# A change to a kernel

A Trainium2 kernel in raw Bass. Each change is traced through the code before it is run; then its result is given, and at the end why.

## The kernel

This version passes the check below. Parts that the changes do not touch are left out, as marked.

~~~python
from collections import deque
from contextlib import ExitStack
import numpy as np
import concourse.bass as bass
from concourse import mybir
ALU = mybir.AluOpType
ACT = mybir.ActivationFunctionType
AX = mybir.AxisListType
F32 = mybir.dt.float32
F16 = mybir.dt.float16
I32 = mybir.dt.int32
U32 = mybir.dt.uint32
NBT = 16
D = 256
EPS = 1e-5
NT0 = 47
NT1 = 127
# ... lines 18 to 23 stand in the diff
          (("k1", 256), ("v1r", 256), ("r1", 256), ("o1", 256), ("fr", 256), ("fk", 1024)),
          (("q2", 512), ("kv2", 1024)),
          (("r0", 16), ("sg", 128), ("su", 128), ("gw", 32)))
WCOLS = {}
WIDTH = []
for _i, _piece in enumerate(PIECES):
    _at = 0
    for _n, _w in _piece:
        WCOLS[_n] = (_i, _at, _w)
        _at += _w
    WIDTH.append(_at)
VEC = ["w1_b", "v1_b", "cw0", "cw1", "cw2", "Dss", "g1", "b1", "td", "tf", "mk", "mv", "mr", "g2", "b2",
       "gx", "bx", "gl", "bl"]
# ... lines 37 to 43 stand in the diff
ROWS = ["w2_b", "bo", "br", "gb"]
class Engine:
    def __init__(self, sem, chained):
        self.q, self.sem, self.n, self.seen, self.chained = [], sem, 0, {}, chained
    def wait(self, *handles):
        for sem, value in handles:
            if self.seen.get(id(sem), 0) < value:
                self.seen[id(sem)] = value
                self.q.append((sem, value))
    def __call__(self, fn, *a, w=(), sig=True, free=False, **kw):
# ... lines 54 to 56 left out
        if sig:
            self.n += 1
            self.q.append((fn, a, kw, self.sem, 1))
        else:
            self.q.append((fn, a, kw, None, 0))
        return (self.sem, self.n)
    def dma(self, fn, out, in_, lane, w=(), **kw):
        self.wait(*w)
        if lane.n:
            self.wait((lane.sem, lane.n))
        lane.n += 16
        self.q.append((fn, (out, in_), kw, lane.sem, 16))
        return (lane.sem, lane.n)
    def gather(self, fn, out, src, idx, lane, w=()):
        self.wait(*w)
        if lane.n:
# ... lines 73 to 78 stand in the diff
        if lane.n:
            self.wait((lane.sem, lane.n))
        lane.n += 16
        def run(eng):
            at = eng.value_load(index, min_val=0, max_val=most)
            eng.dma_start(out, src[bass.ds(at * size, size), :]).then_inc(lane.sem, 16)
        self.q.append((run,))
        return (lane.sem, lane.n)
    def copy_at(self, index, most, size, out, src, w=()):
        self.wait(*w)
        self.n += 1
        def run(eng):
            at = eng.value_load(index, min_val=0, max_val=most)
            eng.tensor_copy(out, src[:, bass.ds(at * size, size)]).then_inc(self.sem, 1)
        self.q.append((run,))
        return (self.sem, self.n)
    def emit(self, eng):
        for item in self.q:
            if len(item) == 1:
                item[0](eng)
            elif len(item) == 2:
                eng.wait_ge(item[0], item[1])
            else:
                fn, a, kw, sem, n = item
# ... lines 103 to 105 left out
class Lane:
    def __init__(self, sem):
        self.sem, self.n = sem, 0
class Slots:
    def __init__(self, items):
        self.q = deque((i, ()) for i in items)
    def get(self):
        return self.q.popleft()
    def put(self, item, *handles):
        self.q.append((item, handles))
def pipeline(items, every=1):
    live, items, n = [], deque(items), 0
    while items or live:
        if items and n % every == 0:
            live.append(items.popleft())
        live = [g for g in live if next(g, "end") != "end"]
        n += 1
def build(nc, ins, out):
    with ExitStack() as ctx:
        nsem = [0]
        def sem():
            nsem[0] += 1
            return ctx.enter_context(nc.semaphore(f"s{nsem[0]}"))
        T = Engine(sem(), False)
        V = Engine(sem(), True)
        A = Engine(sem(), False)
        G = Engine(sem(), True)
        S = Engine(sem(), False)
# ... lines 134 to 137 left out
        def alloc(n):
            at = top[0]
            top[0] += (n + 15) // 16 * 16
            assert top[0] <= limit[0], top[0]
            return arena[:, at:at + n]
        def view(ap, off, dims, p0=0, p1=128):
            base = ap[p0:p1, off:off + 1]
            return bass.AP(tensor=base.tensor, offset=base.offset, ap=[list(base.ap[0])] + [list(d) for d in dims])
        def barrier():
            marks = [(e.sem, e.n) for e in (T, V, A, G)]
            for e in (T, V, A, G, S):
                e.wait(*marks)
        def mm(o, l, r, start, stop, w=(), sig=False):
            return T(t.matmul, o, l, r, start=start, stop=stop, w=w, sig=sig, skip_group_check=True)
        def tr(o, i, idn, w=(), sig=False):
            return T(t.transpose, o, i, idn, w=w, sig=sig)
        def sbc(e, n):
            return e[:, n:n + 1]
        X = alloc(16 * D)
        XT = alloc(2 * 2048)
# ... lines 158 to 172 left out
        def wcol(name, kc, c0=0, n=None):
            i, at, width = WCOLS[name]
# ... lines 175 to 179 left out
        def cc(name, i=0, n=None):
            at, width = CST[name]
            return cst[:, at + i:at + i + (width - i if n is None else n)]
        def row(name, dims, n=0):
            return view(rows, D * ROWS.index(name) + n, dims)
        ident = cc("ident")
        xv = ins["x"].rearrange("(g b t) f -> g t b f", g=4, b=4)
        cv = ins["ctx"].rearrange("(g b t) f -> g t b f", g=4, b=4)
        def load_w(i):
            return S.dma(s.dma_start, view(W[i], 0, [[WIDTH[i], 2], [1, WIDTH[i]]]), ins[f"w{i}"].rearrange("(k p) n -> p k n", p=128), Lane(sem()))
        h_abc = S.dma(s.dma_start, abc[:, 0:96], ins["abc"], Lane(sem()))
        h_vec = S.dma(s.dma_start, vec[:, 0:2 * len(VEC)], ins["vec"], Lane(sem()))
        h_cst = S.dma(s.dma_start, cst, ins["cst"], Lane(sem()))
        h_x, h_w = [], [None] * 5
        for g in range(4):
            h_x.append(S.dma(s.dma_start, view(X, g * 1024, [[256, 4], [1, 256]]), xv[g], Lane(sem())))
            if g == 0:
                h_w[0] = load_w(0)
        h_rows = S.dma(s.dma_start, rows, ins["rows"], Lane(sem()))
        for e in (T, V, A, G):
            e.wait(h_cst)
        ps = Slots(range(8))
        def bank(i):
            return banks[i][:, :]
        def layernorm(src, dst, nb, w=(), act=False):
            st, sw = stats.get()
            V.wait(*w, *sw)
            for b in range(nb):
                V(v.bn_stats, st[:, 6 * b:6 * b + 6], src(b), free=b > 0)
            for b in range(nb):
                V(v.bn_aggr, st[:, 24 + 2 * b:26 + 2 * b], st[:, 6 * b:6 * b + 6], free=b > 0)
            ve = view(st, 25, [[2, nb]])
            h = V(v.tensor_scalar, st[:, 32:32 + nb], ve, EPS, None, ALU.add)
            hp = G(p.tensor_tensor, st[:, 40:40 + nb], st[:, 32:32 + nb], cc("mhalf", 0, nb), ALU.pow, w=[h])
            yield
            V.wait(hp)
            for b in range(nb):
                h = V(v.tensor_scalar, dst(b), src(b), st[:, 24 + 2 * b:25 + 2 * b], st[:, 40 + b:41 + b],
                      ALU.subtract, ALU.mult, free=b > 0)
            stats.put(st, h)
            return h
        def to_feature(src, w, nb=4, nk=2):
            got = []
# ... lines 223 to 239 left out
        kd = nc.dram_tensor("kd", [256, 256], F32, kind="Internal").ap()
# ... lines 241 to 257 left out
        h_kd = S.dma(s.dma_start, kd.rearrange("(m c) j -> c m j", m=2), view(K, 0, [[256, 2], [1, 256]]), Lane(sem()), w=[hk])
# ... lines 259 to 264 left out
        lanes = [Lane(sem()) for _ in range(5)]
        def load_toeplitz(q):
            tb, tw = mP.get()
            src = bass.AP(tensor=kd.tensor, offset=q * 16 * 256, ap=[[1, 128], [256, 16], [1, 128]])
            return tb, S.dma(s.dma_start, view(tb, 0, [[128, 16], [1, 128]]), src, lanes[q % 5], w=[h_kd, *tw])
        toeplitz = deque(load_toeplitz(q) for q in range(5))
        def phase_a(g):
# ... lines 272 to 275 left out
            xs = [XT[:, kc * 2048 + g * 512:kc * 2048 + g * 512 + 512] for kc in range(2)]
# ... lines 277 to 293 left out
            ys = []
            for j in range(3):
                for m, cb, h in cbs:
                    if j == 0:
                        y, yw = cy.get()
# ... lines 299 to 303 left out
            done = []
            for (m, cb, _), (_, y, y4, h) in zip(cbs, ys):
                convbuf.put(cb, h)
                y2, yw = cy.get()
# ... lines 308 to 310 left out
            ys = done
# ... lines 312 to 321 left out
        pipeline([phase_a(g) for g in range(4)])
# ... lines 323 to 349 left out
        pipeline([state_space(q) for q in range(16)])
        for i in (1, 4, 2):
            h_w[i] = load_w(i)
        h_late = [S.dma(s.dma_start, view(wo2, 0, [[256, 4], [1, 256]]), ins["wo2"].rearrange("(k p) n -> p k n", p=128), Lane(sem())),
                  S.dma(s.dma_start, view(wfv, 0, [[256, 8], [1, 256]]), ins["wfv"].rearrange("(k p) n -> p k n", p=128), Lane(sem())),
                  S.dma(s.dma_start, wsd, ins["wsd"], Lane(sem())),
                  S.dma(s.dma_start, b2r[0:16, :], ins["b2"], Lane(sem()))]
# ... lines 357 to 359 left out
        def phase_b(g):
# ... lines 361 to 365 left out
            hb = G(p.tensor_tensor, xg.rearrange("p (b f) -> p b f", b=4), xg.rearrange("p (b f) -> p b f", b=4), row("w2_b", [[0, 4], [1, 256]]), ALU.add, w=[h_rows, h_x[g], h_xt[g]])
            yield
            T.wait(hz)
            for b2 in range(2):
# ... lines 370 to 375 left out
                xx = X[:, g * 1024 + b2 * 512:g * 1024 + b2 * 512 + 512]
# ... lines 377 to 382 left out
        pipeline([phase_b(g) for g in range(4)])
# ... lines 384 to 386 left out
        yg = Slots([held[:, i * 256:(i + 1) * 256] for i in range(8)])
        lg, pr, mi, idf, sm1 = (held[:, at:at + n] for at, n in ((0, 256), (256, 256), (512, 128), (640, 32), (672, 64)))
        OH = held[:, 736:992].bitcast(F16)
        xd0 = nc.dram_tensor("xd0", [2048, 256], F32, kind="Internal").ap()
        h_xd = []
# ... lines 392 to 403 left out
        h_sel = S.dma(s.dma_start, sel, ins["sel"], Lane(sem()))
        clane = [Lane(sem()) for _ in range(2)]
# ... lines 406 to 437 left out
        def pre_c(g):
            c = C[g]
            cb, hc = c["ctx"]
            xg = xrow(g)
            for kc, bk, h in to_feature(lambda b, kc: xg(b)[:, kc * 128:kc * 128 + 128], [h_x1[g]]):
                hx = A(a.activation, XT[:, kc * 2048 + g * 512:kc * 2048 + g * 512 + 512], bank(bk), ACT.Copy, w=[h])
# ... lines 444 to 457 left out
            T.wait(hx, hct, h_w[1])
# ... lines 459 to 579 left out
        def choose_c(g):
            h_xd.append(S.dma(s.dma_start, xd0[512 * g:512 * g + 512, :].rearrange("(c p) f -> p c f", p=128), view(X, g * 1024, [[256, 4], [1, 256]]), Lane(sem()), w=[h_x1[g]]))
# ... lines 582 to 602 left out
            C[g]["oh"] = V(v.tensor_tensor, view(OH, 128 * g, [[16, 8], [1, 16]]), view(idf, 8 * g, [[1, 8], [0, 16]]), view(cc("iota"), 0, [[0, 8], [1, 16]]), ALU.is_equal)
# ... lines 604 to 623 left out
        def nothing():
            yield
        for g in range(2):
            load_c(g)
        for _ in pre_c(0):
            pass
        pre, post, es, slot = None, None, None, [0]
# ... lines 631 to 655 left out
        for _ in post:
            pass
        for _ in post_c(3):
# ... lines 659 to 661 left out
        tri16 = alloc(64).bitcast(F16)
        ones16 = alloc(64).bitcast(F16)
        def route(E, KK, NT, OH, oh_h, keep, spare, big, o):
# ... lines 665 to 672 left out
            V(v.tensor_copy, tri16, cc("tri"))
            V(v.tensor_copy, ones16, cc("ones"), free=True)
            hm = V(v.tensor_copy, view(iok, 0, [[KK, 128], [1, KK]]), view(cc("iota"), 0, [[1, 128], [0, KK]]), free=True)
            b1, w1 = ps.get()
            b2, w2 = ps.get()
            T.wait(hm, oh_h, *w1, *w2)
# ... lines 679 to 685 left out
            V(v.tensor_copy, view(o["cs"], 0, ec), view(bank(b2), 0, [[1, E], [E, 16]]), w=[h2])
            V(v.tensor_copy, view(o["t16"], 0, ec), view(cc("later"), 0, [[0, E], [1, 16]]))
            V(v.tensor_tensor_scan, o["ex"], o["t16"], o["cs"], 0.0, ALU.mult, ALU.add)
            yield
            V(v.tensor_tensor, view(o["t16"], 0, ec), view(o["ex"], 15, [[16, E], [0, 16]]), view(cc("iota128"), 0, [[0, E], [1, 16]]), ALU.is_gt)
            V(v.tensor_tensor, o["ex"], o["ex"], o["cs"], ALU.subtract)
            V(v.tensor_reduce, o["ti"], view(o["t16"], 0, ec), AX.X, ALU.add)
            h1 = V(v.tensor_tensor_scan, o["te"], cc("ones", 0, E), o["ti"], 0.0, ALU.mult, ALU.add)
# ... lines 694 to 696 left out
            V(v.tensor_tensor, o["ti"], o["te"], o["ti"], ALU.subtract)
            ex3 = view(o["ex"], 0, [[1, 16], [16, E]])
            V(v.scalar_tensor_tensor, ex3, view(o["ti"], 0, [[0, 16], [1, E]]), 128.0, ex3, ALU.mult, ALU.add)
            hb = V(v.tensor_tensor, ex3, view(bank(b1), 0, [[E, 16], [1, E]]), ex3, ALU.add, w=[h])
# ... lines 701 to 705 left out
            V(v.tensor_tensor, view(big, 0, [[KK * E, 16], [E, KK], [1, E]]), view(OH, 0, [[KK * E, 16], [E, KK], [1, E]]), view(o["ex"], 0, [[1, 16], [0, KK], [16, E]]), ALU.mult)
# ... lines 707 to 709 left out
            pi, ti, hl = o["posi"].bitcast(I32), o["pos"].bitcast(I32), o["hl"].bitcast(F16)
# ... lines 711 to 716 left out
            o["hexp"] = V(v.tensor_scalar, o["exp"].bitcast(I32), bank(b3)[:, 128:128 + NT], float(E - 1), None, ALU.min, w=[h3])
# ... lines 718 to 750 left out
        for _ in route(16, 2, NT0, OH, h, alloc, alloc, r["big"], r):
# ... lines 752 to 761 left out
        wring = Slots([alloc(ROW0) for _ in range(5)])
        xring = Slots([alloc(256) for _ in range(5)])
        xtr = Slots([alloc(256) for _ in range(2)])
        hr = Slots([XT[:, 2048:3072], XT[:, 3072:4096], alloc(1024)])
        yr = Slots([alloc(256) for _ in range(3)])
        wl = [Lane(sem()) for _ in range(8)]
        xl = [Lane(sem()) for _ in range(8)]
        yl = [Lane(sem()) for _ in range(3)]
        G.wait(r["h"], *h_xd)
        S.wait(r["hexp"])
        exps, gidx = r["exp"].bitcast(I32), r["gidx"].bitcast(I32)
        wbank = ins["bank0"]
        h_ys, first = [], []
        def tile0(i):
            wt, ww = wring.get()
            hw = S.dma_at(exps[0:1, i:i + 1], 15, 128, wt, wbank, wl[i % 5], w=[*ww, *first[i - 1:i]])
            xt_, xw = xring.get()
            hx = G.gather(p.indirect_dma_start, xt_, xd0, gidx[:, i:i + 1], xl[i % 5], w=xw)
# ... lines 780 to 784 left out
            T.wait(hx, *bw)
# ... lines 786 to 788 left out
            xt2, xw = xtr.get()
# ... lines 790 to 793 left out
            hb, hbw = hr.get()
            for mg in range(2):
                bk, bw = ps.get()
                T.wait(*bw)
                hs = []
# ... lines 799 to 823 left out
            yb, yw = yr.get()
# ... lines 825 to 830 left out
        pipeline([tile0(i) for i in range(NT0)])
        for e in (T, V, A, G):
            e.wait(*h_ys[-3:])
        G.wait(*h_ys)
        barrier()
        cl = [Lane(sem()) for _ in range(8)]
        posi = posi0.bitcast(I32)
        def comb0(g):
            got = {}
# ... lines 840 to 847 left out
            hx = []
            for b2 in range(2):
# ... lines 850 to 854 left out
                xx = X[:, g * 1024 + b2 * 512:g * 1024 + b2 * 512 + 512]
# ... lines 856 to 858 left out
            for kk in range(2):
                for b in range(4):
                    buf, hb = got[b, kk]
                    xx = X[:, (4 * g + b) * 256:(4 * g + b) * 256 + 256]
# ... lines 863 to 870 left out
        XN = Slots([alloc(2 * 516) for _ in range(2)])
# ... lines 872 to 889 left out
            V(v.tensor_scalar, view(dec, 512 * m + 1, [[128, 4], [1, 127]]), view(cc("ones"), 0, [[0, 4], [1, 127]]), sbc(sm2, 2 + m), None, ALU.mult)
        for _ in range(2):
# ... lines 892 to 894 left out
        def affine(src, hs, gn, bn):
            xn, xw = XN.get()
# ... lines 897 to 900 left out
        def phase_e(g):
            xg = lambda b: X[:, (4 * g + b) * 256:(4 * g + b) * 256 + 256]
            yield from comb0(g)
            xb, xw = xnb.get()
# ... lines 905 to 924 left out
            for m in range(2):
# ... lines 926 to 942 left out
                s1, w1 = sa.get()
                s2, w2 = sbb.get()
# ... lines 945 to 970 left out
            xb, xw = xnb.get()
# ... lines 972 to 996 left out
            for b2 in range(2):
# ... lines 998 to 1002 left out
                t_, tw = th.get()
                h2 = A(a.activation, t_, bank(bk), ACT.Tanh, scale=0.5, w=[h, *tw])
                ps.put(bk, h2)
                ths.append((t_, h2))
# ... lines 1007 to 1009 left out
            for b2 in range(2):
                bk, bw = ps.get()
                T.wait(*bw)
                for b in range(2):
                    for m in range(8):
                        h = mm(bank(bk)[:, b * 256:(b + 1) * 256], kb[:, m * 512 + (2 * b2 + b) * 128:m * 512 + (2 * b2 + b) * 128 + 128], wfv[:, m * 256:m * 256 + 256], m == 0, m == 7, sig=(b == 1 and m == 7))
                t_, h2 = ths[b2]
                h3 = V(v.scalar_tensor_tensor, t_, t_, 1.0, bank(bk), ALU.add, ALU.mult, w=[h, h2])
                ps.put(bk, h3)
                xx = X[:, g * 1024 + b2 * 512:g * 1024 + b2 * 512 + 512]
                h3 = V(v.scalar_tensor_tensor, xx, t_, 0.5, xx, ALU.mult, ALU.add, w=[hxx])
                th.put(t_, h3)
            kk_.put(kb, h)
            yield
            yield from layernorm(xg, xg, 4)
            yield
        pipeline([phase_e(g) for g in range(4)], every=2)
# ... lines 1027 to 1042 stand in the diff
        LT = Slots([alloc(2048) for _ in range(2)])
        qT = Slots([alloc(2048) for _ in range(2)])
        kl = Slots([alloc(2048) for _ in range(2)])
        kx = Slots([alloc(512) for _ in range(3)])
        V2 = Slots([alloc(2 * 520) for _ in range(3)])
        rp = Slots([alloc(1024) for _ in range(2)])
        sb = Slots([alloc(512) for _ in range(5)])
        pt = Slots([alloc(512) for _ in range(3)])
# ... lines 1051 to 1053 left out
        clane2 = [Lane(sem())]
        for _ in range(3):
            b, _w = V2.get()
            h = G(p.memset, view(b, 64, [[65, 16], [1, 1]]), 1.0)
            V2.put(b, h)
        F = [dict() for _ in range(4)]
        FB = [dict() for _ in range(16)]
        def pre_f(g):
            c = F[g]
            xg = xrow(g)
            cb, cw = ctxb.get()
            hc = S.dma(s.dma_start, view(cb, 0, [[256, 4], [1, 256]]), cv[g], clane2[0], w=cw)
            xb, xw = xnb.get()
# ... lines 1067 to 1075 left out
            cg = lambda b: cb[:, b * 256:(b + 1) * 256]
# ... lines 1077 to 1101 left out
        def keys_f(g, b):
# ... lines 1103 to 1109 left out
            V(v.tensor_tensor, view(rb, 0, [[64, 8], [1, 64]]), view(bank(bk), 0, [[64, 8], [1, 64]]), view(cc("cos"), 0, [[0, 8], [1, 64]]), ALU.mult, w=[h, *rw], free=True)
            h = V(v.tensor_tensor, view(rb, 512, [[64, 8], [32, 2], [1, 32]]), view(bank(bk), 32, [[64, 8], [-32, 2], [1, 32]]), view(cc("sin"), 0, [[0, 8], [32, 2], [1, 32]]), ALU.mult, free=True)
            ps.put(bk, h)
            hr = G(p.tensor_tensor, rb[:, 0:512], rb[:, 0:512], rb[:, 512:1024], ALU.add, w=[h])
# ... lines 1114 to 1116 left out
            for src in range(2):
                bk, bw = ps.get()
                T.wait(*bw)
                at = 1024 - 1024 * src
# ... lines 1121 to 1130 left out
            T.wait(hr, *bw)
# ... lines 1132 to 1137 left out
        def block_f(g, b, r_):
# ... lines 1139 to 1165 left out
            for j in range(2):
                hd = 2 * (2 * (r_ % 2) + j) + r_ // 2
                o_ = bank(pb[hd // 4][0])[:, (hd % 4) * 65:(hd % 4) * 65 + 65]
                for sc in range(2):
                    h = mm(o_, b2[:, j * 256 + sc * 128:j * 256 + sc * 128 + 128], vb[:, 520 * sc + hd * 65:520 * sc + hd * 65 + 65], sc == 0, sc == 1, sig=(j == 1 and sc == 1))
            pt.put(b2, h)
            if r_ == 3:
                V2.put(vb, h)
                o, ow = oc2.get()
                V.wait(h, *ow)
                for i in range(2):
                    V(v.reciprocal, m_[:, 16 + 4 * i:20 + 4 * i], view(bank(pb[i][0]), 64, [[65, 4]]))
                    ho = V(v.tensor_tensor, view(o, 256 * i, [[64, 4], [1, 64]]), view(bank(pb[i][0]), 0, [[65, 4], [1, 64]]), view(m_, 16 + 4 * i, [[1, 4], [0, 64]]), ALU.mult)
                    ps.put(pb[i][0], ho)
                sm.put(m_, ho)
                c["o"], c["ho"] = o, ho
# ... lines 1182 to 1239 stand in the diff
            o = c["o"]
            bk, bw = ps.get()
            T.wait(c["ho"], *bw)
            for m in range(4):
                h = tr(bank(bk)[:, m * 128:(m + 1) * 128], o[:, m * 128:(m + 1) * 128], ident, sig=(m == 3))
            oc2.put(o, h)
            ot, tw = oT2.get()
            hot = A(a.activation, ot, bank(bk), ACT.Copy, w=[h, *tw])
# ... lines 1248 to 1251 left out
            for m in range(4):
                h = mm(bank(bk)[:, 0:256], ot[:, m * 128:(m + 1) * 128], wo2[:, m * 256:(m + 1) * 256], m == 0, m == 3, sig=(m == 3))
# ... lines 1254 to 1257 left out
            h = yield from layernorm(lambda _b: xg, lambda _b: xg, 1)
            yield
            if b == 3:
                yield from choose_f(g, h)
                yield
        items = [pre_f(0)] + [nothing() for _ in range(7)] + [keys_f(0, 0)] + [nothing() for _ in range(4)]
        last = None
        for g in range(4):
            for b in range(4):
# ... lines 1267 to 1270 left out
                    n = 4 * g + b + 1
                    blocks.insert(0, keys_f(n // 4, n % 4))
                if b == 0 and g < 3:
                    blocks.insert(2, pre_f(g + 1))
                items += blocks
                last = (g, b)
        pipeline(items + [nothing() for _ in range(3)] + [post_f(*last)])
# ... lines 1278 to 1338 stand in the diff
            yield
            bk, bw = ps.get()
            T.wait(h, hw, *bw)
            for u in range(2):
                for j in range(2):
                    h = mm(bank(bk)[0:I, u * 128:(u + 1) * 128], wt[:, (2 * u + j) * I:(2 * u + j) * I + I], xt2[:, j * 128:(j + 1) * 128], j == 0, j == 1, sig=(u == 1 and j == 1))
            xtr.put(xt2, h)
            hb, hbw = hr.get()
            h = A(a.activation, hb[0:I, 0:128], bank(bk)[0:I, 0:128], ACT.Silu, w=[h, *hbw])
            yield
            h = V(v.tensor_tensor, hb[0:I, 0:128], bank(bk)[0:I, 128:256], hb[0:I, 0:128], ALU.mult, w=[h], free=True)
            ps.put(bk, h)
            yield
            bk, bw = ps.get()
            h = mm(bank(bk)[:, 0:256], hb[0:I, 0:128], wt[0:I, 4 * I:4 * I + 256], True, True, w=[h, *bw], sig=True)
            if I == 128:
                wring.put(wt, h)
            else:
# ... lines 1357 to 1367 stand in the diff
            for name in ("sg", "su"):
                bk, bw = ps.get()
                T.wait(*bw)
                for kc in range(2):
                    h = mm(bank(bk), wcol(name, kc), XT[:, kc * 2048 + g * 512:kc * 2048 + g * 512 + 512], kc == 0, kc == 1, sig=(kc == 1))
                bks.append(bk)
            s_, sw = sh.get()
            h = A(a.activation, s_, bank(bks[0]), ACT.Silu, w=[h, *sw])
            hs = V(v.tensor_tensor, s_, bank(bks[1]), s_, ALU.mult, w=[h], free=True)
            ps.put(bks[0], hs)
            ps.put(bks[1], hs)
            yield
            for b in range(4):
                c = 4 * g + b
                bk, bw = ps.get()
                h = mm(bank(bk)[:, 0:256], s_[:, b * 128:b * 128 + 128], wsd, True, True, w=[hs, *bw, *h_late], sig=True)
# ... lines 1384 to 1445 stand in the diff
            yield
        pipeline([comb1(c) for c in range(16)])
        S.wait(*h_out)
        block = ctx.enter_context(nc.Block())
        @block.sync
        def _(e):
            S.emit(e)
# ... lines 1453 to 1462 left out
        def _(e):
            G.emit(e)
def constants():
    c = np.zeros((128, NC), np.float32)
    def put(name, val):
        at, w = CST[name]
        c[:, at:at + w] = val
    r = np.arange(128)
    put("ident", np.eye(128))
    put("tri", r[:, None] < r[None, :])
    put("ones", 1.0)
    put("iota", r[None, :])
    put("iota128", 128.0 * np.arange(16)[None, :])
    put("tok", r[:, None] + 128.0 * np.arange(16)[None, :])
    put("part", r[:, None])
    even = (r // 16) % 2 == 0
    put("mask", np.stack([even, ~even], 1) / 16.0)
    put("mhalf", -0.5)
    put("less", (np.arange(4)[None, :] < np.arange(4)[:, None]).reshape(1, 16))
    put("later", (np.arange(16) > 0)[None, :])
# ... lines 1483 to 1488 stand in the diff
    r = np.arange(128)
    lines = (r[:, None] % 32 == np.arange(4)[None, :])[:, :, None].repeat(128, 2).reshape(128, 512)
    halves = np.broadcast_to(np.arange(32)[None, :] < 16, (128, 32))
    return np.concatenate([lines, halves, ~halves], 1).astype(np.float32)
def kernel(**inputs):
    import concourse.bacc as bacc
    from concourse.bass_utils import run_bass_kernel_spmd as run
    I = {k: np.asarray(x) for k, x in inputs.items()}
    cat = lambda xs: np.ascontiguousarray(np.concatenate(xs, 1))
    pieces = [
        [I["L0_attn_w1_w"].T, I["L0_attn_v1_w"].T, I["L0_attn_w2_w"].T],
        [I["L0_xattn_Wq"].T, I["L0_xattn_Wk"].T, I["L0_xattn_Wv"].T, I["L0_xattn_Wo"].T],
        [I["L1_attn_Wk"], I["L1_attn_Wv"], I["L1_attn_Wr"], I["L1_attn_Wo"], I["L1_attn_Wfr"], I["L1_attn_Wfk"]],
        [I["L1_xattn_Wq"], I["L1_xattn_Wkv"]],
        [I["L0_ffn_Wr"], I["L1_ffn_shared_w_gate"], I["L1_ffn_shared_w_up"], I["L1_ffn_gate_weight"].T]]
    col = lambda x: x.reshape(2, 128).T
    cw = I["L0_attn_conv_w"]
    vec = cat([col(x) for x in (
        I["L0_attn_w1_b"], I["L0_attn_v1_b"], cw[:, 0, 0], cw[:, 0, 1], cw[:, 0, 2], I["L0_attn_D_ssm"],
        I["L1_attn_ln1_g"], I["L1_attn_ln1_b"], I["L1_attn_time_decay"], I["L1_attn_time_first"],
        I["L1_attn_mix_k"], I["L1_attn_mix_v"], I["L1_attn_mix_r"], I["L1_attn_ln2_g"], I["L1_attn_ln2_b"],
# ... lines 1510 to 1531 left out
~~~

## The check

Each version is built for the chip and then run in the instruction-level simulator with its race detector on. The run must end, and the outputs must be finite and agree with the reference within bounds. A version can fail by a data race, a semaphore race, a deadlock, NaN or inf, wrong values, a read of memory that it has not written, or a refusal by the build. The simulator fills memory that was never written with NaN and refuses most reads of bytes that still belong to an earlier tile. The race detector takes semaphore waits and drains, with what follows from them, as order. Queue order serves between TensorE's matmuls and transposes, except in the row-tile case below; on another engine it does not order a compute instruction's write after an earlier compute instruction's read, whatever the distance. It also counts as data races, when nothing orders them, two engines on one PSUM bank and 32-partition quadrant, reads included; two matmuls from different row tiles of one tiling mode into one bank and quadrant; and two Pool instructions in which different Q7 cores both read or both write the same 16 partitions, the cores being counted from each operand's start partition. A wait on an engine's compute instruction covers its earlier compute instructions. Most reads of SBUF or PSUM bytes last written under another tensor's name are refused, padding included.

## Change 1, to the kernel above

~~~diff
--- before.py
+++ after.py
@@ -18,6 +18,8 @@
 NTA = 31
 ROW0 = 2048 + 2048 + 8
 ROW1 = 256 + 256 + 256
+ROWX = 258
+YS = 128 * (NT1 + NTA)
 ROWA = 128 + 128 + 256
 PIECES = ((("w1", 256), ("v1", 256), ("w2", 256)),
           (("q0", 256), ("k0", 256), ("v0", 256), ("o0", 256)),
@@ -37,7 +39,7 @@
 CST = {}
 _at = 0
 for _n, _w in (("ident", 128), ("tri", 128), ("ones", 128), ("iota", 128), ("iota128", 16), ("tok", 16),
-               ("part", 1), ("mask", 2), ("mhalf", 16), ("less", 16), ("later", 16), ("cos", 64), ("sin", 64)):
+               ("part", 1), ("mask", 2), ("mhalf", 16), ("less", 16), ("later", 16), ("cos", 64), ("sin", 64), ("slot", 7)):
     CST[_n] = (_at, _w)
     _at += _w
 NC = _at
@@ -73,6 +75,23 @@
             self.wait((lane.sem, lane.n))
         lane.n += 16
         self.q.append((fn, (out, None, src, bass.IndirectOffsetOnAxis(ap=idx, axis=0)), {}, lane.sem, 16))
+        return (lane.sem, lane.n)
+    def scatter(self, fn, dst, idx, src, lane, w=()):
+        self.wait(*w)
+        if lane.n:
+            self.wait((lane.sem, lane.n))
+        lane.n += 16
+        self.q.append((fn, (dst, bass.IndirectOffsetOnAxis(ap=idx, axis=0), src, None), {}, lane.sem, 16))
+        return (lane.sem, lane.n)
+    def fill_at(self, fn, row, most, n, dst, src, lane, w=()):
+        self.wait(*w)
+        if lane.n:
+            self.wait((lane.sem, lane.n))
+        lane.n += 16
+        def run(eng):
+            at = eng.value_load(row, min_val=0, max_val=most)
+            fn(dst[bass.ds(at, n), :], src).then_inc(lane.sem, 16)
+        self.q.append((run,))
         return (lane.sem, lane.n)
     def dma_at(self, index, most, size, out, src, lane, w=()):
         self.wait(*w)
@@ -1027,16 +1046,36 @@
         barrier()
         limit[0] = 53200
         top[0], limit[0] = 45776, 53200
-        xd1 = nc.dram_tensor("xd1", [2048, 256], F32, kind="Internal").ap()
-        h_xd1 = []
-        score = alloc(1536)
-        sc_, sb_, gs8 = score[:, 0:512], score[:, 512:1024], score[:, 1024:1536]
-        gs, cmp_, cmp2, gmask = alloc(64), alloc(256), alloc(256), alloc(64)
-        mx1, mi1, id6 = alloc(128), alloc(128), alloc(96)
-        OH6h = alloc(1536).bitcast(F16)
-        big6 = alloc(3072)
-        tw6, twn, ida = alloc(96), alloc(32), alloc(16)
-        OHA = alloc(128).bitcast(F16)
+        xs1 = nc.dram_tensor("xs1", [(32 * 17 + 1) * 128, ROWX], F32, kind="Internal").ap()
+        xsa = nc.dram_tensor("xsa", [(16 * 17 + 1) * 128, ROWX], F32, kind="Internal").ap()
+        ys1 = nc.dram_tensor("ys1", [YS + 7 * 2048, 256], F32, kind="Internal").ap()
+        XB = Slots([alloc(7 * ROWX) for _ in range(2)])
+        sc_, sb_, gs8 = alloc(128), alloc(128), alloc(128)
+        gs, cmp_, cmp2, gmask = alloc(16), alloc(64), alloc(64), alloc(16)
+        mx1, mi1, id6 = alloc(32), alloc(32), alloc(24)
+        OH6h = alloc(384).bitcast(F16)
+        OHA = alloc(32).bitcast(F16)
+        big6 = alloc(768)
+        tw6, twn, ida = alloc(24), alloc(32), alloc(4)
+        tri16, ones16 = alloc(64).bitcast(F16), alloc(64).bitcast(F16)
+        run = alloc(48)
+        run1, runa = run[:, 0:32], run[:, 32:48]
+        zi, none = alloc(48), alloc(ROWX)
+        at1, ata = alloc(128), alloc(64)
+        pk = alloc(28)
+        pki = alloc(4 * 28)
+        V(v.tensor_copy, tri16, cc("tri"))
+        V(v.tensor_copy, ones16, cc("ones"), free=True)
+        V(v.tensor_scalar, run1, cc("iota", 0, 32), 2176.0, None, ALU.mult, free=True)
+        h = V(v.tensor_scalar, runa, cc("iota", 0, 16), 2176.0, None, ALU.mult, free=True)
+        for b in [XB.get()[0] for _ in range(2)]:
+            h = V(v.memset, view(b, 6 * ROWX + 256, [[1, 1]]), 0.1, free=True)
+            XB.put(b, h)
+        sl = [Lane(sem()) for _ in range(7)]
+        h_s1, h_sa = [], []
+        h_none = V(v.memset, none, 0.0, free=True)
+        h_s1.append(S.dma(s.dma_start, xs1[32 * 2176:32 * 2176 + 128, :], none[:, 0:ROWX], Lane(sem()), w=[h_none]))
+        h_sa.append(S.dma(s.dma_start, xsa[16 * 2176:16 * 2176 + 128, :], none[:, 0:ROWX], Lane(sem())))
         top[0], limit[0] = marks[3], 45776
         ctxb = Slots([alloc(1024)])
         xnb = Slots([alloc(1024)])
@@ -1182,58 +1221,94 @@
             yield
         FR = {}
         def choose_f(g, hx):
-            h_xd1.append(S.dma(s.dma_start, xd1[512 * g:512 * g + 512, :].rearrange("(c p) f -> p c f", p=128), view(X, g * 1024, [[256, 4], [1, 256]]), Lane(sem()), w=[hx]))
+            if g:
+                A.wait(FR[g - 1])
             bk, h = yield from logits(g, "gw", 32, hx)
-            s_, sb1 = sc_[:, 128 * g:128 * g + 128], sb_[:, 128 * g:128 * g + 128]
-            h = A(a.activation, s_, bank(bk)[:, 0:128], ACT.Exp, scale=-1.0, w=[h])
+            h = A(a.activation, sc_, bank(bk)[:, 0:128], ACT.Exp, scale=-1.0, w=[h])
             ps.put(bk, h)
             yield
-            V(v.tensor_scalar, s_, s_, 1.0, None, ALU.add, w=[h])
-            V(v.reciprocal, s_, s_)
-            V(v.tensor_tensor, view(sb1, 0, [[32, 4], [1, 32]]), view(s_, 0, [[32, 4], [1, 32]]), row("gb", [[0, 4], [1, 32]]), ALU.add)
+            V(v.tensor_scalar, sc_, sc_, 1.0, None, ALU.add, w=[h])
+            V(v.reciprocal, sc_, sc_)
+            V(v.tensor_tensor, view(sb_, 0, [[32, 4], [1, 32]]), view(sc_, 0, [[32, 4], [1, 32]]), row("gb", [[0, 4], [1, 32]]), ALU.add)
             yield
             for i in range(16):
-                V(v.max, gs8[:, 128 * g + 8 * i:128 * g + 8 * i + 8], sb1[:, 8 * i:8 * i + 8], free=i > 0)
-            gsg, gm = gs[:, 16 * g:16 * g + 16], gmask[:, 16 * g:16 * g + 16]
-            V(v.tensor_tensor, gsg, view(gs8, 128 * g, [[8, 16]]), view(gs8, 128 * g + 1, [[8, 16]]), ALU.add)
-            yield
-            cg, dg = cmp_[:, 64 * g:64 * g + 64], cmp2[:, 64 * g:64 * g + 64]
-            c3, d3 = view(cg, 0, [[16, 4], [4, 4], [1, 4]]), view(dg, 0, [[16, 4], [4, 4], [1, 4]])
-            gi, gj = view(gsg, 0, [[4, 4], [1, 4], [0, 4]]), view(gsg, 0, [[4, 4], [0, 4], [1, 4]])
+                V(v.max, gs8[:, 8 * i:8 * i + 8], sb_[:, 8 * i:8 * i + 8], free=i > 0)
+            V(v.tensor_tensor, gs, view(gs8, 0, [[8, 16]]), view(gs8, 1, [[8, 16]]), ALU.add)
+            yield
+            c3, d3 = view(cmp_, 0, [[16, 4], [4, 4], [1, 4]]), view(cmp2, 0, [[16, 4], [4, 4], [1, 4]])
+            gi, gj = view(gs, 0, [[4, 4], [1, 4], [0, 4]]), view(gs, 0, [[4, 4], [0, 4], [1, 4]])
             V(v.tensor_tensor, c3, gj, gi, ALU.is_equal)
             V(v.tensor_tensor, d3, gj, gi, ALU.is_gt, free=True)
             V(v.tensor_tensor, c3, c3, view(cc("less"), 0, [[0, 4], [4, 4], [1, 4]]), ALU.mult)
             V(v.tensor_tensor, c3, c3, d3, ALU.add)
-            V(v.tensor_reduce, gm, view(cg, 0, [[4, 16], [1, 4]]), AX.X, ALU.add)
-            yield
-            V(v.tensor_scalar, gm, gm, 2.0, None, ALU.is_lt)
-            V(v.tensor_scalar, dg[:, 0:16], gm, 1.0, 3e38, ALU.subtract, ALU.mult)
-            s8 = view(sb1, 0, [[8, 16], [1, 8]])
-            V(v.tensor_tensor, s8, s8, view(gm, 0, [[1, 16], [0, 8]]), ALU.mult)
-            V(v.tensor_tensor, s8, s8, view(dg, 0, [[1, 16], [0, 8]]), ALU.add)
-            yield
-            for c in range(4 * g, 4 * g + 4):
-                V(v.max, mx1[:, 8 * c:8 * c + 8], sb_[:, 32 * c:32 * c + 32], free=c > 4 * g)
-            for c in range(4 * g, 4 * g + 4):
-                V(v.max_index, mi1.bitcast(U32)[:, 8 * c:8 * c + 8], mx1[:, 8 * c:8 * c + 8], sb_[:, 32 * c:32 * c + 32], free=c > 4 * g)
-            V(v.tensor_copy, view(id6, 24 * g, [[6, 4], [1, 6]]), view(mi1.bitcast(U32), 32 * g, [[8, 4], [1, 6]]))
-            yield
-            V(v.tensor_tensor, view(OH6h, 768 * g, [[32, 24], [1, 32]]), view(id6, 24 * g, [[1, 24], [0, 32]]), view(cc("iota"), 0, [[0, 24], [1, 32]]), ALU.is_equal)
-            V(v.tensor_tensor, view(big6, 768 * g, [[192, 4], [32, 6], [1, 32]]), view(OH6h, 768 * g, [[192, 4], [32, 6], [1, 32]]), view(s_, 0, [[32, 4], [0, 6], [1, 32]]), ALU.mult)
-            yield
-            tg = tw6[:, 24 * g:24 * g + 24]
-            t3, w1, w2 = view(tg, 0, [[6, 4], [1, 6]]), twn[:, 4 * g:4 * g + 4], twn[:, 16 + 4 * g:20 + 4 * g]
-            V(v.tensor_reduce, tg, view(big6, 768 * g, [[32, 24], [1, 32]]), AX.X, ALU.add)
+            V(v.tensor_reduce, gmask, view(cmp_, 0, [[4, 16], [1, 4]]), AX.X, ALU.add)
+            yield
+            V(v.tensor_scalar, gmask, gmask, 2.0, None, ALU.is_lt)
+            V(v.tensor_scalar, cmp2[:, 0:16], gmask, 1.0, 3e38, ALU.subtract, ALU.mult)
+            s8 = view(sb_, 0, [[8, 16], [1, 8]])
+            V(v.tensor_tensor, s8, s8, view(gmask, 0, [[1, 16], [0, 8]]), ALU.mult)
+            V(v.tensor_tensor, s8, s8, view(cmp2, 0, [[1, 16], [0, 8]]), ALU.add)
+            yield
+            for c in range(4):
+                V(v.max, mx1[:, 8 * c:8 * c + 8], sb_[:, 32 * c:32 * c + 32], free=c > 0)
+            for c in range(4):
+                V(v.max_index, mi1.bitcast(U32)[:, 8 * c:8 * c + 8], mx1[:, 8 * c:8 * c + 8], sb_[:, 32 * c:32 * c + 32], free=c > 0)
+            V(v.tensor_copy, view(id6, 0, [[6, 4], [1, 6]]), view(mi1.bitcast(U32), 0, [[8, 4], [1, 6]]))
+            if g:
+                V.wait(F[g - 1]["ranked"])
+            oh = V(v.tensor_tensor, view(OH6h, 0, [[32, 24], [1, 32]]), view(id6, 0, [[1, 24], [0, 32]]), view(cc("iota"), 0, [[0, 24], [1, 32]]), ALU.is_equal)
+            mg = mi1.bitcast(I32)
+            V(v.tensor_scalar, mg, mg, 1, None, ALU.logical_shift_right)
+            V(v.tensor_copy, ida, view(mg, 0, [[8, 4]]))
+            oh = V(v.tensor_tensor, view(OHA, 0, [[16, 4], [1, 16]]), view(ida, 0, [[1, 4], [0, 16]]), view(cc("iota"), 0, [[0, 4], [1, 16]]), ALU.is_equal)
+            yield
+            bk, bw = ps.get()
+            T.wait(oh, *bw)
+            for at, lhs in ((0, tri16), (192, ones16)):
+                for kk in range(6):
+                    mm(bank(bk)[:, at:at + 128], lhs, view(OH6h, kk * 32, [[192, 4], [1, 32]]), kk == 0, kk == 5)
+                h = mm(bank(bk)[:, at + 128:at + 192], lhs, OHA, True, True, sig=(at > 0))
+            F[g]["ranked"] = h
+            V(v.tensor_tensor, view(big6, 0, [[192, 4], [32, 6], [1, 32]]), view(OH6h, 0, [[192, 4], [32, 6], [1, 32]]), view(sc_, 0, [[32, 4], [0, 6], [1, 32]]), ALU.mult)
+            t3, w1, w2 = view(tw6, 0, [[6, 4], [1, 6]]), twn[:, 0:4], twn[:, 16:20]
+            FR[g] = V(v.tensor_reduce, tw6, view(big6, 0, [[32, 24], [1, 32]]), AX.X, ALU.add)
             V(v.tensor_reduce, w1, t3, AX.X, ALU.add)
             V(v.tensor_scalar, w1, w1, 1e-20, None, ALU.add)
             V(v.reciprocal, w2, w1)
             V(v.tensor_tensor, t3, t3, view(w2, 0, [[1, 4], [0, 6]]), ALU.mult)
-            V(v.tensor_scalar, tg, tg, 0.2, None, ALU.mult)
-            yield
-            mg = mi1.bitcast(I32)[:, 32 * g:32 * g + 32]
-            V(v.tensor_scalar, mg, mg, 1, None, ALU.logical_shift_right)
-            V(v.tensor_copy, ida[:, 4 * g:4 * g + 4], view(mg, 0, [[8, 4]]))
-            FR[g] = V(v.tensor_tensor, view(OHA, 64 * g, [[16, 4], [1, 16]]), view(ida, 4 * g, [[1, 4], [0, 16]]), view(cc("iota"), 0, [[0, 4], [1, 16]]), ALU.is_equal)
+            V(v.tensor_scalar, tw6, tw6, 0.2, None, ALU.mult)
+            yield
+            V.wait(h)
+            for c in range(4):
+                V(v.tensor_tensor, at1[:, 32 * c:32 * c + 32], bank(bk)[:, 32 * c:32 * c + 32], run1, ALU.add)
+                V(v.tensor_tensor, ata[:, 16 * c:16 * c + 16], bank(bk)[:, 128 + 16 * c:144 + 16 * c], runa, ALU.add, free=True)
+                V(v.tensor_tensor, run1, bank(bk)[:, 192 + 32 * c:224 + 32 * c], run1, ALU.add)
+                h = V(v.tensor_tensor, runa, bank(bk)[:, 320 + 16 * c:336 + 16 * c], runa, ALU.add, free=True)
+            ps.put(bk, h)
+            if g == 3:
+                F[g]["counted"] = V(v.tensor_copy, zi.bitcast(I32), run)
+            V(v.tensor_tensor, view(big6, 0, [[192, 4], [32, 6], [1, 32]]), view(OH6h, 0, [[192, 4], [32, 6], [1, 32]]), view(at1, 0, [[32, 4], [0, 6], [1, 32]]), ALU.mult)
+            V(v.tensor_tensor, ata, OHA, ata, ALU.mult, free=True)
+            V(v.tensor_reduce, pk[:, 0:24], view(big6, 0, [[32, 24], [1, 32]]), AX.X, ALU.add)
+            V(v.tensor_reduce, pk[:, 24:28], view(ata, 0, [[16, 4], [1, 16]]), AX.X, ALU.add, free=True)
+            at = pki.bitcast(I32)[:, 28 * g:28 * g + 28]
+            hp = V(v.tensor_copy, at, pk)
+            yield
+            for c in range(4):
+                b, w = XB.get()
+                xx = X[:, (4 * g + c) * 256:(4 * g + c + 1) * 256]
+                hc = A(a.activation, view(b, 0, [[ROWX, 7], [1, 256]]), view(xx, 0, [[0, 7], [1, 256]]), ACT.Copy, w=[hx, *w])
+                F[g]["copied"] = hc
+                V(v.tensor_copy, view(b, 256, [[ROWX, 6]]), tw6[:, 6 * c:6 * c + 6], w=w)
+                hd = V(v.tensor_scalar, view(b, 257, [[ROWX, 7]]), cc("slot"), 896.0 * (4 * g + c), None, ALU.add, free=True)
+                hs = []
+                for kk in (6, 0, 1, 2, 3, 4, 5):
+                    i = 24 + c if kk == 6 else 6 * c + kk
+                    h = G.scatter(p.indirect_dma_start, xsa if kk == 6 else xs1, at[:, i:i + 1], b[:, ROWX * kk:ROWX * kk + ROWX], sl[kk], w=[hc, hd, hp])
+                    (h_sa if kk == 6 else h_s1).append(h)
+                    hs.append(h)
+                XB.put(b, *hs)
+                yield
         def post_f(g, b):
             c = FB[4 * g + b]
             xg = xrow(g)(b)
@@ -1278,61 +1353,87 @@
         barrier()
         limit[0] = 45776
         top[0] = marks[4]
-        h_xd, h6 = h_xd1, FR[3]
         WB = alloc(32 * ROW1)
-        tri16, ones16 = alloc(64).bitcast(F16), alloc(64).bitcast(F16)
-        ys1 = nc.dram_tensor("ys1", [NT1 * 128, 256], F32, kind="Internal").ap()
-        ysa = nc.dram_tensor("ysa", [NTA * 128, 256], F32, kind="Internal").ap()
         h_wb = []
         def load_experts():
             i = len(h_wb)
             h_wb.append(S.dma(s.dma_start, view(WB, 4 * i * ROW1, [[ROW1, 4], [1, ROW1]]), ins["bank1"][512 * i:512 * (i + 1), :].rearrange("(e p) n -> p e n", p=128), Lane(sem())))
         for i in range(4):
             load_experts()
-        r1, ra, spare_at = {}, {}, [0]
-        def spare(n):
-            at = spare_at[0]
-            spare_at[0] += (n + 15) // 16 * 16
-            assert spare_at[0] <= 3072
-            return big6[:, at:at + n]
-        for _ in route(16, 1, NTA, OHA, h6, alloc, spare, alloc(256), ra):
-            pass
-        G.wait(ra["h"], *h_xd)
-        S.wait(ra["hexp"])
         old = arena[:, wo2_at:wo2_at + 3072]
-        aring = Slots([old[:, i * ROWA:(i + 1) * ROWA] for i in range(4)] + [alloc(ROWA) for _ in range(2)])
-        yr = Slots([old[:, 2048 + i * 256:2304 + i * 256] for i in range(4)])
-        xring = Slots([score[:, i * 256:(i + 1) * 256] for i in range(6)])
-        xtr = Slots([alloc(256) for _ in range(3)])
-        hr = Slots([alloc(128) for _ in range(3)])
+        aring = Slots([old[:, i * ROWA:(i + 1) * ROWA] for i in range(6)])
+        yr = Slots([alloc(256) for _ in range(4)])
+        xring = Slots([alloc(ROWX) for _ in range(6)])
+        wring = Slots([alloc(ROW1) for _ in range(3)])
+        xtr = Slots([big6[:, i * 256:(i + 1) * 256] for i in range(3)])
+        hr = Slots([sc_, sb_])
         sh = Slots([alloc(512)])
-        wring = Slots([big6[:, i * ROW1:(i + 1) * ROW1] for i in range(4)])
-        h_ya, h_y1 = [], []
-        yl += [Lane(sem())]
-        def tile1(i, n, I, r, ys, done):
-            exps, gidx = r["exp"].bitcast(I32), r["gidx"].bitcast(I32)
+        twd = alloc(2 * (NTA + NT1))
+        zeros = zi.bitcast(I32)
+        zl = [Lane(sem()) for _ in range(8)]
+        S.wait(F[3]["counted"])
+        A.wait(F[3]["counted"])
+        for e in range(16):
+            h_sa.append(S.fill_at(s.dma_start, zeros[0:1, 32 + e:33 + e], 16 * 2176 - 128, 128, xsa, none[:, 0:ROWX], zl[e % 4]))
+        for e in range(32):
+            h_s1.append(A.fill_at(a.dma_start, zeros[0:1, e:e + 1], 32 * 2176 - 128, 128, xs1, none[:, 0:ROWX], zl[4 + e % 4]))
+        def tables(E, NT, run, o):
+            cnt, t16, ti, te = alloc(E), sh1[:, 0:16 * E], alloc(E), alloc(E)
+            o["exp"], o["blk"] = alloc(NT), alloc(NT)
+            V(v.scalar_tensor_tensor, cnt, cc("iota", 0, E), -2176.0, run, ALU.mult, ALU.add)
+            V(v.tensor_tensor, view(t16, 0, [[16, E], [1, 16]]), view(cnt, 0, [[1, E], [0, 16]]), view(cc("iota128"), 0, [[0, E], [1, 16]]), ALU.is_gt)
+            V(v.tensor_reduce, ti, view(t16, 0, [[16, E], [1, 16]]), AX.X, ALU.add)
+            h = V(v.tensor_tensor_scan, te, cc("ones", 0, E), ti, 0.0, ALU.mult, ALU.add)
+            yield
+            bk, bw = ps.get()
+            T.wait(h, *bw)
+            tr(bank(bk)[0:E, 0:128], te, ident)
+            h = tr(bank(bk)[0:E, 128:256], ti, ident, sig=True)
+            tT, cmp_ = sh2[0:E, 0:256], sh2[0:E, 256:256 + NT]
+            h = V(v.tensor_copy, tT, bank(bk)[0:E, 0:256], w=[h])
+            ps.put(bk, h)
+            h = V(v.tensor_scalar, cmp_, cc("iota", 0, NT)[0:E, :], tT[:, 0:1], None, ALU.is_ge)
+            yield
+            bk, bw = ps.get()
+            T.wait(h, *bw)
+            mm(bank(bk)[:, 0:NT], cc("ones")[0:E, :], cmp_, True, True)
+            h = mm(bank(bk)[:, 128:128 + NT], tT[:, 128:256], cmp_, True, True, sig=True)
+            j = sh3[:, 0:NT]
+            V(v.tensor_tensor, j, cc("iota", 0, NT), bank(bk)[:, 128:128 + NT], ALU.subtract, w=[h])
+            V(v.tensor_scalar, o["exp"].bitcast(I32), bank(bk)[:, 0:NT], float(E - 1), None, ALU.min, free=True)
+            h = V(v.scalar_tensor_tensor, j, bank(bk)[:, 0:NT], 17.0, j, ALU.mult, ALU.add)
+            ps.put(bk, h)
+            o["h"] = V(v.tensor_scalar, o["blk"].bitcast(I32), j, 17.0 * E, None, ALU.min)
+            yield
+        sh1, sh2, sh3 = (WB[:, 24576 - 512 * (i + 1):24576 - 512 * i] for i in range(3))
+        r1, ra = {}, {}
+        h_y = []
+        xl1, yl1 = [Lane(sem()) for _ in range(6)], [Lane(sem()) for _ in range(4)]
+        def tile1(i, n, I, r, xs):
+            exps, blks = r["exp"].bitcast(I32), r["blk"].bitcast(I32)
             xt_, xw = xring.get()
-            hx = G.gather(p.indirect_dma_start, xt_, xd1, gidx[:, i:i + 1], xl[n % 6], w=xw)
-            yield
+            hx = S.dma_at(blks[0:1, i:i + 1], 17 * (16 if I == 64 else 32), 128, xt_[:, 0:ROWX], xs, xl1[n % 6], w=[r["h"], *xw])
             if I == 64 and i % 4 == 3 and len(h_wb) < 8:
                 load_experts()
+            yield
             if I == 64:
                 wt, ww = aring.get()
                 hw = S.dma_at(exps[0:1, i:i + 1], 15, 128, wt[:, 0:ROWA], ins["banka"], wl[n % 6], w=ww)
             yield
-            yield
             bk, bw = ps.get()
             T.wait(hx, *bw)
             for j in range(2):
                 h = tr(bank(bk)[:, j * 128:(j + 1) * 128], xt_[:, j * 128:(j + 1) * 128], ident, sig=(j == 1))
-            xring.put(xt_, h)
+            tw = twd[:, 2 * n:2 * n + 2]
+            V(v.tensor_copy, tw[:, 0:1], xt_[:, 256:257], w=[hx], free=True)
+            hd = V(v.scalar_tensor_tensor, tw.bitcast(I32)[:, 1:2], cc("part"), 128.0 * n, xt_[:, 257:258], ALU.add, ALU.max, free=True)
+            xring.put(xt_, h, hd)
             xt2, xw = xtr.get()
             if I == 128:
                 h = A(a.activation, xt2, bank(bk)[:, 0:256], ACT.Copy, w=[h, *xw])
             else:
                 h = V(v.tensor_copy, xt2, bank(bk)[:, 0:256], w=[h, *xw], free=True)
             ps.put(bk, h)
-            yield
             if I == 128:
                 wt, ww = wring.get()
                 hw = V.copy_at(exps[0:1, i:i + 1], 31, ROW1, wt, WB, w=[*ww, *h_wb])
@@ -1357,11 +1458,11 @@
                 aring.put(wt, h)
             hr.put(hb, h)
             yb, yw = yr.get()
-            h = A(a.activation, yb, bank(bk)[:, 0:256], ACT.Copy, w=[h, *yw])
+            h = A(a.activation, yb, bank(bk)[:, 0:256], ACT.Copy, scale=tw[:, 0:1], w=[h, hd, *yw])
             ps.put(bk, h)
-            h = S.dma(s.dma_start, ys[i * 128:(i + 1) * 128, :], yb, yl[n % 4], w=[h])
+            h = G.scatter(p.indirect_dma_start, ys1, tw.bitcast(I32)[:, 1:2], yb, yl1[n % 4], w=[h, hd])
             yr.put(yb, h)
-            done.append(h)
+            h_y.append(h)
             yield
         def shared(g, last):
             bks = []
@@ -1384,62 +1485,47 @@
                 if b == 3:
                     sh.put(s_, h)
                 xx = X[:, c * 256:(c + 1) * 256]
-                h = V(v.tensor_tensor, xx, bank(bk)[:, 0:256], xx, ALU.add, w=[h, *h_xd], free=True)
+                h = V(v.tensor_tensor, xx, bank(bk)[:, 0:256], xx, ALU.add, w=[h, F[g]["copied"]], free=True)
                 ps.put(bk, h)
                 last[c] = h
                 yield
         h_sh = {}
-        items = [route(32, 6, NT1, OH6h, h6, alloc, alloc, big6, r1)]
-        for i in range(NTA):
-            items.append(tile1(i, i, 64, ra, ysa, h_ya))
-            if i % 7 == 3 and i < 28:
-                items.append(shared(i // 7, h_sh))
-        pipeline(items)
+        for _ in tables(16, NTA, runa, ra):
+            pass
+        S.wait(*h_sa)
+        def all_shared():
+            for g in range(4):
+                yield from shared(g, h_sh)
+        items = [all_shared(), tables(32, NT1, run1, r1)] + [nothing() for _ in range(8)]
+        pipeline(items + [tile1(i, i, 64, ra, xsa) for i in range(NTA)])
         assert len(h_sh) == 16 and len(h_wb) == 8
-        G.wait(*h_ya, r1["h"])
-        V.wait(r1["h"], r1["hexp"])
-        posa = ra["posi"].bitcast(I32)
-        ag = Slots([r1["ex"][:, 0:256], r1["cs"][:, 0:256]])
-        agl = [Lane(sem()) for _ in range(2)]
-        def anchor(c):
-            b, w = ag.get()
-            hb = G.gather(p.indirect_dma_start, b, ysa, posa[:, c:c + 1], agl[c % 2], w=w)
-            yield
-            yield
-            yield
-            yield
-            xx = X[:, c * 256:(c + 1) * 256]
-            h = V(v.scalar_tensor_tensor, xx, b, 0.1, xx, ALU.mult, ALU.add, w=[hb, h_sh[c]], free=True)
-            ag.put(b, h)
-            yield
-        items = []
-        for i in range(NT1):
-            items.append(tile1(i, NTA + i, 128, r1, ys1, h_y1))
-            if i % 7 == 3 and i // 7 < 16:
-                items.append(anchor(i // 7))
-        pipeline(items)
-        G.wait(*h_y1)
-        yg = Slots([big6[:, i * 256:(i + 1) * 256] for i in range(12)])
-        cl = [Lane(sem()) for _ in range(12)]
+        S.wait(*h_s1)
+        V.wait(r1["h"])
+        pipeline([tile1(i, NTA + i, 128, r1, xs1) for i in range(NT1)])
+        S.wait(*h_y)
+        S.wait((V.sem, V.n))
+        yg = Slots([WB[:, i * 1792:(i + 1) * 1792] for i in range(6)])
         acc = Slots([xtr.get()[0] for i in range(3)])
+        cl = [Lane(sem()) for _ in range(6)]
         ol = [Lane(sem()) for _ in range(3)]
-        pos1 = r1["posi"].bitcast(I32)
-        cnt = [0]
+        red = Slots([WB[:, 6 * 1792 + i * 256:6 * 1792 + (i + 1) * 256] for i in range(2)])
         h_out = []
         def comb1(c):
-            got = []
-            for kk in range(6):
-                b, w = yg.get()
-                got.append((b, G.gather(p.indirect_dma_start, b, ys1, pos1[:, 6 * c + kk:6 * c + kk + 1], cl[cnt[0] % 12], w=w)))
-                cnt[0] += 1
+            b, w = yg.get()
+            hb = S.dma(s.dma_start, b, ys1[YS + 896 * c:YS + 896 * (c + 1), :].rearrange("(p k) f -> p (k f)", k=7), cl[c % 6], w=w)
+            yield
+            yield
+            yield
             yield
             xx = X[:, c * 256:(c + 1) * 256]
-            for kk, (b, hb) in enumerate(got):
-                h = V(v.scalar_tensor_tensor, xx, b, sbc(tw6, 6 * c + kk), xx, ALU.mult, ALU.add, w=[hb])
-                yg.put(b, h)
+            t_, tw = red.get()
+            h = V(v.tensor_reduce, t_, view(b, 0, [[1, 256], [256, 7]]), AX.X, ALU.add, w=[hb, *tw], free=True)
+            yg.put(b, h)
+            h = V(v.tensor_tensor, xx, t_, xx, ALU.add, w=[h, h_sh[c]], free=True)
+            red.put(t_, h)
             yield
             ac, aw = acc.get()
-            h = yield from layernorm(lambda b: xx, lambda b: ac, 1, w=aw)
+            h = yield from layernorm(lambda b: xx, lambda b: ac, 1, w=[h, *aw])
             h = S.dma(s.dma_start, out[c * 128:(c + 1) * 128, :], ac, ol[c % 3], w=[h])
             acc.put(ac, h)
             h_out.append(h)
@@ -1483,6 +1569,7 @@
     inv = (1.0 / np.float32(10000.0) ** (np.arange(0, 64, 2, dtype=np.float32) / np.float32(64))).astype(np.float32)
     th = (r.astype(np.float32)[:, None] * inv[None, :]).astype(np.float32)
     put("cos", np.concatenate([np.cos(th), np.cos(th)], 1))
+    put("slot", YS + 7 * r[:, None] + np.arange(7)[None, :])
     put("sin", np.concatenate([-np.sin(th), np.sin(th)], 1))
     return c
 def selectors():
~~~

### Trace

1. The diff in order.
   - Constants: ROWX=258, YS=128*158=20224, and a 7-wide "slot" column in `cst`.
   - Engine: `scatter` and `fill_at` methods.
   - Region 45776..53200: XB, per-group (no longer per-kernel) gate buffers, `run`, `zi`, `none`, `pki`; DRAM xs1, xsa, ys1.
   - `choose_f`: ranks tokens at once and scatters rows of X to expert regions.
   - After the barrier: WB, smaller rings, `fill_at`s, `tables` in place of `route`.
   - `tile1`: loads contiguous blocks, scales by a carried weight, scatters to ys1.
   - `shared` waits on `copied`; `comb1` reduces 7 slots.
   - `constants()` fills "slot".

2. Does the new constant move other memory? The old widths sum to 512+32+1+2+48+128=723, the new to 730. Both round to 736. "slot" has 7 columns, and the put value is [128,7].

3. Does the first region fit? XB 2*1808=3616; sc_, sb_, gs8 384; gs, cmp_, cmp2, gmask 160; mx1, mi1, id6 96; OH6h 384; OHA 32; big6 768; tw6, twn, ida 80; tri16, ones16 128; run and zi 96; none 272; at1, ata 192; pk 32; pki 112. The total is 6352 of 7424 columns.

4. Ranking. OH6h has 768 F16 elements (4 chunks of 192). The matmuls use bank columns 0..127, 128..191, 192..319 and 320..383. Each start clears the written bits of the whole bank, as the Trainium skill's PSUM page states, but groups run one after another and a finished group is not added to again. `T.wait(oh, *bw)` covers both one-hots. `V.wait(F[g - 1]["ranked"])` stands before the next overwrite of OH6h and OHA. `A.wait(FR[g - 1])` guards sc_, whose last V read precedes that reduce.

5. Do `free=True` updates of `run1` and `runa` race? Lines 54 to 56 are unseen; the naming and the chained flag suggest that a non-free V op waits for the previous V count. For chunk 0: at1 reads run1, ata (free) reads runa, run1 is updated non-free, so both reads are complete; runa is then updated free, after ata completed. The next at1 is non-free. `pk[:, 24:28]` is reduced free, but the reduce before it already waited for the ata product. These hold.

6. Row positions. Expert e starts at 2176e. With 2048 tokens the last end is 31*2176+2048=69504, which equals `32 * 2176 - 128`. For anchors, 15*2176+2048=34688=34816-128. All values are below 2^24, so fp32 is exact on VectorE.

7. XB. Trip g=0, c=0: A copies X seven times at stride 258, V writes columns 256 (six) and 257 (seven). The seventh weight, 0.1, is memset at 6*258+256=1804<1806. Each scatter waits hc, hd, hp. The put holds all seven scatters, and both A and V wait on `w` at reuse. Lane sl[kk] waits its former value before each increment. Destination rows are unique by rank, so the duplicate-index warning of the Trainium skill's DMA page does not bite.

8. Can an xs1 row be read unwritten? Expert with 130 tokens: 2 tiles, rows 0..255 read; tokens fill 0..129 and `fill_at` fills 130..257. An empty expert gets no tile. Tiles beyond the total: exp=E, j=i-total+17E, clipped to 17E, the zeroed spare block. `most` is 544 or 272, inside 545 and 273 blocks. Fills never overlap token rows, nor the spare block (69504+128=69632).
   `none` is written by V: S waits h_none, A waits F[3]["counted"], a later V count. zi is covered by the same handle. `S.wait(*h_sa)` and `S.wait(*h_s1)` include scatters, spare and fills before each set of reads.

9. `tables`. cnt=run-2176e; t16 counts 128k below cnt, giving ceil, with 16 for 2048. te is the inclusive sum. Transposes give [E,128]; cmp_ is i>=te; the matmuls give exp and the sum of ti. j = i - sum + 17*exp. Correct. exp is written before o["h"], so S's wait on r["h"] covers `value_load` of both; V waits r1["h"] for `copy_at`.

10. The scratch sh1..sh3 lies at WB 23040..24575, and load 7 writes 21504..24575. Is that a race? Loads 4..7 are issued at tiles 3, 7, 11, 15. Tile 15's `dma_at` waits for xring slot of tile 9, that is a T transpose and V's hd traced long after `tables(32)` (items 1 against 19). Its last V and T uses are earlier counts. Tables 16 and 32 reuse sh2: V's tT write waits T's new transposes, behind T's older matmuls. Closed.

11. Ring sizes in tile1's segments: xring get 1, put 3 (6 slots); aring get 2, put 6 (6 slots); xtr get 3, put 4 (3); wring get 3, put 6: tile i+3 gets in the round in which tile i, older and run first, puts, so 3 suffice; hr get 4, put 6: 2 suffice. Every wait names an instruction traced earlier, so no cycle forms.

12. Output rows. hd = max(part+128n, slot value). Real rows carry 20224+7p+k+896c, above any 128n+part (at most 20223); zero rows take their own dump row. hd is V to int32 in SBUF, legal. A's scale pointer and G's index both wait hd, which covers the weight copy. xring is returned with h and hd. All 7 slots of every token are written once, so comb1's 896-row read is fully written; `S.wait(*h_y)` precedes it.

13. Does comb1 overwrite live WB? yg covers 0..10751, red 10752..11263. `S.wait((V.sem, V.n))` orders DMAs after the last `copy_at`; red's first V write waits hb, issued after that. acc reuses xtr without handles, but T's reads precede A, the G scatter, h_y and hb. yg is held four rounds with 6 slots. X: `shared` waits `copied`, comb1 waits h_sh[c]; layernorm waits h.

14. Second region: WB plus yr 1024, xring 1632, wring 2304, sh 512, twd 320 and tables 144+320, so 24576+6256=30832 columns. marks[4] and the removed `route` allocations are not printed, so the total cannot be formed; sizeable old allocations disappear with it. The extra ps bank in choose_f is held for one round; the other holders in block_f are partly unprinted.

15. Weighing: no certain fault appears. The riskiest access is the block read of xs1 past an expert's last token, closed by the 128-row `fill_at` and `S.wait(*h_s1)`; next is the WB scratch, closed by tile 15's xring wait. Remaining doubt is unseen space, bank counts, and how the unordered scatters into one DRAM tensor are judged; their addresses are disjoint. The forecast is a pass.

Verdict before the run: it passes the check (chance of passing: 77 in 100).

### Result

The version passed the check.

## Why change 1 passed

A near version failed with a data race:

~~~text
RaceCondition: Single-core race (core 0)
WRITE(ys1) without proper synchronization with prior op WRITE(ys1) that updates s91 to 32, but this WRITE only waited on s91 >= 16. Both are SDMA packets (numbered per (queue, engine) ring, over the whole run, in the order their producers registered them): prior is packets on SWDGE queue 0 (qPoolDynamic) engines 0,1,2,3,4,5,6,7,8,9,10,11,12,13,14,15 (#195 on engine 0); current is packets on SWDGE queue 0 (qPoolDynamic) engines 0,1,2,3,4,5,6,7,8,9,10,11,12,13,14,15 (#196 on engine 0): the two DMAs spray these bytes over their engines differently (or the simulator does not know which engine move [cut]
[cut]
~~~

From that version to this one:

~~~diff
--- before.py
+++ after.py
@@ -20,4 +20,5 @@
 ROW1 = 256 + 256 + 256
 ROWX = 258
+YS = 128 * (NT1 + NTA)
 ROWA = 128 + 128 + 256
 PIECES = ((("w1", 256), ("v1", 256), ("w2", 256)),
@@ -1048,5 +1049,5 @@
         xs1 = nc.dram_tensor("xs1", [(32 * 17 + 1) * 128, ROWX], F32, kind="Internal").ap()
         xsa = nc.dram_tensor("xsa", [(16 * 17 + 1) * 128, ROWX], F32, kind="Internal").ap()
-        ys1 = nc.dram_tensor("ys1", [1 + 7 * 2048, 256], F32, kind="Internal").ap()
+        ys1 = nc.dram_tensor("ys1", [YS + 7 * 2048, 256], F32, kind="Internal").ap()
         XB = Slots([alloc(7 * ROWX) for _ in range(2)])
         sc_, sb_, gs8 = alloc(128), alloc(128), alloc(128)
@@ -1300,5 +1301,5 @@
                 F[g]["copied"] = hc
                 V(v.tensor_copy, view(b, 256, [[ROWX, 6]]), tw6[:, 6 * c:6 * c + 6], w=w)
-                hd = V(v.tensor_scalar, view(b.bitcast(I32), 257, [[ROWX, 7]]), cc("slot"), 896.0 * (4 * g + c), None, ALU.add, free=True)
+                hd = V(v.tensor_scalar, view(b, 257, [[ROWX, 7]]), cc("slot"), 896.0 * (4 * g + c), None, ALU.add, free=True)
                 hs = []
                 for kk in (6, 0, 1, 2, 3, 4, 5):
@@ -1425,5 +1426,6 @@
                 h = tr(bank(bk)[:, j * 128:(j + 1) * 128], xt_[:, j * 128:(j + 1) * 128], ident, sig=(j == 1))
             tw = twd[:, 2 * n:2 * n + 2]
-            hd = V(v.tensor_copy, tw, xt_[:, 256:258], w=[hx], free=True)
+            V(v.tensor_copy, tw[:, 0:1], xt_[:, 256:257], w=[hx], free=True)
+            hd = V(v.scalar_tensor_tensor, tw.bitcast(I32)[:, 1:2], cc("part"), 128.0 * n, xt_[:, 257:258], ALU.add, ALU.max, free=True)
             xring.put(xt_, h, hd)
             xt2, xw = xtr.get()
@@ -1511,5 +1513,5 @@
         def comb1(c):
             b, w = yg.get()
-            hb = S.dma(s.dma_start, b, ys1[1 + 896 * c:1 + 896 * (c + 1), :].rearrange("(p k) f -> p (k f)", k=7), cl[c % 6], w=w)
+            hb = S.dma(s.dma_start, b, ys1[YS + 896 * c:YS + 896 * (c + 1), :].rearrange("(p k) f -> p (k f)", k=7), cl[c % 6], w=w)
             yield
             yield
@@ -1568,5 +1570,5 @@
     th = (r.astype(np.float32)[:, None] * inv[None, :]).astype(np.float32)
     put("cos", np.concatenate([np.cos(th), np.cos(th)], 1))
-    put("slot", 1 + 7 * r[:, None] + np.arange(7)[None, :])
+    put("slot", YS + 7 * r[:, None] + np.arange(7)[None, :])
     put("sin", np.concatenate([-np.sin(th), np.sin(th)], 1))
     return c
~~~

The easiest place to break is the output scatter of padding rows. Rows zero-filled by `fill_at` or the spare block carry slot 0. In the near version that slot was an int copied straight into the index, so every padding row of every tile went to row 0 of `ys1`. Scatters of neighbouring tiles use different lanes (`yl1[n % 4]`), and each waits only for its own lane's former value. The message fits: the prior write takes s91 to 32, while the current one has waited only for 16. That is likely a lane's second scatter against one of the next tiles on another lane. The message does not name the row.

The passing line is `cc("part"), 128.0 * n, xt_[:, 257:258], ALU.add, ALU.max`. A padding row goes to 128n+p, which differs for every tile and partition and is at most 128*157+127=20223. Real rows start at `YS`=20224, and each token and slot has its own row. The enlarged tensor, the float slot and the shifted read in `comb1` go with it.

The rule is in the message: two DMA writes to the same bytes need an order. The Trainium skill's DMA page agrees that nothing orders DMAs across engines. The near `comb1` read from row 1 on, so the row 0 data was never used. Harm on a chip is not to be expected (not run).

The trace in hindsight. The forecast was right. Step 12 decided it: "zero rows take their own dump row", with the correct bound 20223 against 20224. Step 15 ranked the tail fill and the WB scratch above this place, though the near version broke on the dump rows.

One number is false. Step 14 says "tables 144+320". With padding, `tables(16, ...)` takes 3*16+2*32=112 columns and `tables(32, ...)` takes 3*32+2*128=352. The sum is 464 either way, so 6256 and 30832 stand.

Step 5 rested on left-out lines for what `free` means, and step 14 on the unprinted `marks[4]` and bank holders. The pass settles, for the build and simulator, the space, the banks and the acceptance of unordered scatters with disjoint rows.

To carry over. When indirect scatters on several lanes replace plain stores, check where the padding rows go: a dump row shared by scatters that nothing orders is an unordered write between DMAs even if nobody reads it, so give each tile and partition its own row, as here, or order the scatters by waits.
